# A change to a kernel

A Trainium2 kernel in Tile for eight cores. Each change is traced through the code before it is run; then its result is given, and at the end why.

## The inputs

From the reference program:

~~~python
kernel_name = 'mk_adj_resnorm_d2_adj_r2_282e44'
~~~

The reference program's inputs, by name, type and shape, before any split over the cores:

~~~text
x: bfloat16 [8, 1024, 128]
adj: bfloat16 [1024, 1024]
L0_gnn_W1: bfloat16 [128, 256]
L0_gnn_W2: bfloat16 [256, 512]
L0_gnn_W3: bfloat16 [512, 128]
L1_gnn_Wg0: bfloat16 [128, 128]
L1_gnn_bg0: bfloat16 [128]
L1_gnn_Wg1: bfloat16 [128, 128]
L1_gnn_bg1: bfloat16 [128]
L1_gnn_Wih: bfloat16 [4, 512, 128]
L1_gnn_Whh: bfloat16 [4, 512, 128]
L1_gnn_bih: bfloat16 [4, 512]
L1_gnn_bhh: bfloat16 [4, 512]
~~~

## The kernel

This version passes the check below.

~~~python
from contextlib import ExitStack
import concourse.bass as bass
import concourse.tile as tile
from concourse import mybir
from concourse.replica_groups import get_cc_xor_peer_info
ENG = mybir.EngineType
BF = mybir.dt.bfloat16
F32 = mybir.dt.float32
ACT = mybir.ActivationFunctionType
ALU = mybir.AluOpType
PSUM = bass.MemoryType.PSUM
P = 128
EPS = 1e-5
STREAMS = ((0, 384), (384, 768), (768, 1024))
GATES = (1, 0, 3, 2)
def input_shard_spec():
    return {"x": (("core_a", "core_b", "hbm"), None, None)}
def kernel(tc, ins, outs):
    nc = tc.nc
    out = outs[0]
    x, adj = ins["x"], ins["adj"]
    with (
        tc.tile_pool(name="const", bufs=1) as const,
        tc.tile_pool(name="work", bufs=2) as work,
        tc.tile_pool(name="cell", bufs=4) as cell,
    ):
        ones = const.tile([P, 512], BF, name="ones")
        nc.vector.memset(ones[:], 1.0)
        xs = const.tile([P, 8, P], BF, name="xs")
        for hf in range(2):
            nc.scalar.dma_start(
                out=xs[:, hf * 4:hf * 4 + 4, :], in_=x[0, hf * 512:hf * 512 + 512].rearrange("(t p) f -> p t f", p=P)
            )
        w1 = const.tile([P, 256], BF, name="w1")
        nc.scalar.dma_start(out=w1[:], in_=ins["L0_gnn_W1"][:, :])
        at = const.tile([P, 8, 1024], BF, name="at")
        wt = const.tile([P, 8, 1024], BF, name="wt")
        for nt in range(8):
            nc.sync.dma_start_transpose(
                out=at[:, :, nt * P:(nt + 1) * P], in_=adj[nt * P:(nt + 1) * P, :]
            )
        w2 = const.tile([P, 2, 512], BF, name="w2")
        nc.sync.dma_start(out=w2[:], in_=ins["L0_gnn_W2"].rearrange("(k p) h -> p k h", p=P))
        w3 = const.tile([P, 4, P], BF, name="w3")
        nc.sync.dma_start(out=w3[:], in_=ins["L0_gnn_W3"].rearrange("(k p) h -> p k h", p=P))
        wg = []
        for l in range(2):
            t = const.tile([P, P], BF, name=f"wg{l}")
            nc.sync.dma_start(out=t[:], in_=ins[f"L1_gnn_Wg{l}"][:, :])
            wg.append(t)
        bg0 = const.tile([P, P], BF, name="bg0")
        nc.sync.dma_start(out=bg0[:], in_=ins["L1_gnn_bg0"].rearrange("(o h) -> o h", o=1).to_broadcast([P, P]))
        bg1 = const.tile([P, P], BF, name="bg1")
        nc.gpsimd.memset(bg1[:], 0.0)
        nc.sync.dma_start(out=bg1[0:1, :], in_=ins["L1_gnn_bg1"].rearrange("(o h) -> o h", o=1))
        bg1_all = const.tile([P, P], BF, name="bg1_all")
        nc.sync.dma_start(out=bg1_all[:], in_=ins["L1_gnn_bg1"].rearrange("(o h) -> o h", o=1).to_broadcast([P, P]))
        wihT = const.tile([P, 1, 2048], BF, name="wihT")
        whhT = const.tile([P, 1, 1536], BF, name="whhT")
        nc.sync.dma_start_transpose(out=wihT[:], in_=ins["L1_gnn_Wih"].rearrange("s g h -> (s g) h"))
        nc.sync.dma_start_transpose(out=whhT[:], in_=ins["L1_gnn_Whh"][1:4].rearrange("s g h -> (s g) h"))
        bias = const.tile([P, 2048], BF, name="bias")
        nc.gpsimd.memset(bias[:], 0.0)
        nc.sync.dma_start(out=bias[0:1, :], in_=ins["L1_gnn_bih"].rearrange("(o s) g -> o (s g)", o=1))
        nc.sync.dma_start(out=bias[1:2, :], in_=ins["L1_gnn_bhh"].rearrange("(o s) g -> o (s g)", o=1))
        mhalf = const.tile([P, 8], F32, name="mhalf")
        nc.vector.memset(mhalf[:], -0.5)
        frac = const.tile([P, 1], BF, name="frac")
        nc.vector.memset(frac[:], 1.0 / P)
        ident = const.tile([P, P], BF, name="ident")
        nc.gpsimd.memset(ident[:], 1.0)
        nc.gpsimd.affine_select(
            out=ident[:], in_=ident[:], pattern=[[-1, P]], base=0, channel_multiplier=1,
            compare_op=ALU.is_equal, fill=0.0,
        )
        warm = work.tile([P, 1], BF, name="warm")
        nc.scalar.activation(warm[:], ones[:, 0:1], ACT.Sigmoid)
        mine = [const.tile([P, 2, P], BF, name=f"mine{i}") for i in range(4)]
        every = [const.tile([P, 8, 2, P], BF, name=f"every{i}") for i in range(4)]
        def centered(t, k, name):
            s = work.tile([P, k], F32, name="s" + name)
            for i in range(0, k, 2):
                nc.vector.tensor_reduce(
                    out=s[:, i:i + 2], in_=t[:, i:i + 2, :], axis=mybir.AxisListType.X, op=ALU.add, negate=True
                )
            nc.vector.tensor_scalar_mul(out=s[:], in0=s[:], scalar1=1.0 / P)
            c = const.tile([P, k, P], BF, name="c" + name)
            nc.gpsimd.tensor_tensor(
                out=c[:], in0=t[:], in1=s[:].rearrange("p (k o) -> p k o", o=1).to_broadcast([P, k, P]), op=ALU.add
            )
            return c
        yb = const.tile([P, 1024], BF, name="yb")
        sq = const.tile([P, 1024], BF, name="sq")
        u0 = const.tile([P, 8, P], BF, name="u0")
        rstd = const.tile([P, 8], F32, name="rstd")
        toss = const.tile([P, 2], F32, name="toss")
        h0T = const.tile([P, 1024], BF, name="h0T")
        u1 = const.tile([P, 8, P], BF, name="u1")
        x1T = const.tile([P, 1024], BF, name="x1T")
        epst = const.tile([P, 1], F32, name="epst")
        nc.vector.memset(epst[:], EPS)
        cmat = const.tile([P, P], BF, name="cmat")
        nc.gpsimd.tensor_scalar(out=cmat[:], in0=ident[:], scalar1=1.0 / P, scalar2=None, op0=ALU.subtract)
        H = const.tile([P, 1024], BF, name="H")
        last = const.tile([P, 256], BF, name="last")
        psum = ExitStack()
        banks = psum.enter_context(tc.tile_pool(name="banks", bufs=8, space=PSUM))
        if True:
            free = [banks.tile([P, 512], F32, name="bank") for _ in range(8)]
            a2p = [[free.pop(0) for nh in range(2)] for c in range(2)]
            def mm():
                free.append(free.pop(0))
                return free[-1]
            def take():
                return free.pop(0)
            ps = mm()
            for i in range(8):
                nc.tensor.matmul(ps[:], lhsT=ones[:, :P], rhs=ones[:], start=True, stop=True)
            h1 = const.tile([P, 8, 256], BF, name="h1")
            def layer2(i):
                for nh in range(i // 4 + 1):
                    hi = min(i + 1, nh * 4 + 4)
                    for c in range(2):
                        nc.tensor.matmul(
                            a2p[c][nh][:, :hi * P - nh * 512], lhsT=h1[:, i, c * P:(c + 1) * P],
                            rhs=wt[:, i, nh * 512:hi * P], start=i == nh * 4, stop=i == 7, skip_group_check=True,
                        )
                    if nh == i // 4:
                        for mt in range(i):
                            for c in range(2):
                                nc.tensor.matmul(
                                    a2p[c][nh][:, i * P - nh * 512:(i + 1) * P - nh * 512],
                                    lhsT=h1[:, mt, c * P:(c + 1) * P], rhs=wt[:, mt, i * P:(i + 1) * P],
                                    start=False, stop=False, skip_group_check=True,
                                )
            manual = ExitStack()
            manual.enter_context(tc.manual_schedule(engines={ENG.PE, ENG.Activation, ENG.DVE, ENG.Pool, ENG.SP}))
            a1s = [None] * 8
            def layer1(nt):
                ns = slice(nt * P, (nt + 1) * P)
                nc.vector.tensor_tensor(out=wt[:, :, ns], in0=at[:, :, ns], in1=at[:, :, ns], op=ALU.mult)
                ps = mm()
                for mt in range(8):
                    nc.tensor.matmul(ps[:, :P], lhsT=xs[:, mt, :], rhs=wt[:, mt, ns], start=mt == 0, stop=mt == 7)
                a1s[nt] = work.tile([P, P], BF, name="a1")
                nc.scalar.activation(a1s[nt][:], ps[:, :P], ACT.Copy)
            def expand1(nt):
                ps = mm()
                nc.tensor.matmul(ps[:, :256], lhsT=a1s[nt][:], rhs=w1[:], start=True, stop=True)
                nc.scalar.activation(h1[:, nt, :], ps[:, :256], ACT.Relu)
            for nt in range(8):
                layer1(nt)
                if nt:
                    expand1(nt - 1)
                if nt > 1:
                    layer2(nt - 2)
            expand1(7)
            layer2(6)
            layer2(7)
            xc = centered(xs, 8, "x")
            w3c = centered(w3, 4, "w")
            s3 = const.tile([P, 8, P], BF, name="s3")
            a2 = const.tile([P, 2, 1024], BF, name="a2")
            h2 = const.tile([P, 4, 1024], BF, name="h2")
            def evac_relu(eng, out, ps):
                if eng:
                    nc.vector.tensor_scalar_max(out=out, in0=ps, scalar1=0.0)
                else:
                    nc.scalar.activation(out, ps, ACT.Relu)
            def evac(eng, out, ps):
                if eng:
                    nc.vector.tensor_copy(out=out, in_=ps)
                else:
                    nc.scalar.activation(out, ps, ACT.Copy)
            def hidden(nh, hcs):
                ns = slice(nh * 512, nh * 512 + 512)
                for hc in hcs:
                    ps = mm()
                    for k in range(2):
                        nc.tensor.matmul(ps[:], lhsT=w2[:, k, hc * P:(hc + 1) * P], rhs=a2[:, k, ns], start=k == 0, stop=k == 1)
                    evac_relu(hc % 2, h2[:, hc, ns], ps[:])
            def support(nh):
                ps = mm()
                for q in range(4):
                    nt = nh * 4 + q
                    for k in range(4):
                        nc.tensor.matmul(
                            ps[:, q * P:(q + 1) * P], lhsT=h2[:, k, nt * P:(nt + 1) * P], rhs=w3c[:, k, :],
                            start=k == 0, stop=k == 3,
                        )
                evac(1 - nh, s3[:, nh * 4:nh * 4 + 4, :], ps[:].rearrange("p (a b) -> p a b", a=4))
            def aggregate(pt, lhs, w, lo, hi, mts, start=False):
                for mt in mts:
                    nc.tensor.matmul(
                        pt, lhsT=lhs[:, mt, :], rhs=w[:, mt, lo:hi], start=start and mt == 0, stop=mt == 7,
                        skip_group_check=True,
                    )
            for nh in range(2):
                for c in range(2):
                    evac(c, a2[:, c, nh * 512:nh * 512 + 512], a2p[c][nh][:])
            free += [t for pair in a2p for t in pair]
            hidden(0, range(4))
            hidden(1, range(4))
            support(0)
            support(1)
            nc.scalar.activation(toss[:, 0:1], s3[:, 4, 0:1], ACT.Sqrt, bias=epst[:], scale=0.0)
        yp = [None] * 4
        def third(nh, m0):
            for g in range(2):
                q = nh * 2 + g
                if m0 == 0:
                    yp[q] = mm()[:, :256]
                    for i in range(2):
                        nc.tensor.matmul(
                            yp[q][:, i * P:i * P + P], lhsT=xc[:, q * 2 + i, :], rhs=ident[:], start=i == 0, stop=False,
                            skip_group_check=True,
                        )
                aggregate(yp[q], s3, wt, q * 256, q * 256 + 256, range(m0, m0 + 4))
        def squares(q):
            nc.scalar.activation(sq[:, q * 256:q * 256 + 256], yp[q], ACT.Square)
        def plain(eng, q):
            evac(eng, yb[:, q * 256:q * 256 + 256], yp[q])
        def scale(nh):
            ts = slice(nh * 4, nh * 4 + 4)
            vp = mm()
            for q in range(4):
                lo = nh * 512 + q * P
                nc.tensor.matmul(vp[:, q:q + 1], lhsT=sq[:, lo:lo + P], rhs=frac[:], start=True, stop=True)
            nc.scalar.activation(rstd[:, ts], vp[:, :4], ACT.Sqrt, bias=epst[:])
            nc.vector.reciprocal(out=rstd[:, ts], in_=rstd[:, ts])
        def first_weights(nh):
            ps = mm()
            for q in range(4):
                lo = nh * 512 + q * P
                nc.tensor.matmul(ps[:, q * P:(q + 1) * P], lhsT=yb[:, lo:lo + P], rhs=wg[0][:], start=True, stop=True)
            for q in range(4):
                nt = nh * 4 + q
                nc.vector.scalar_tensor_tensor(
                    out=u0[:, nt, :], in0=ps[:, q * P:(q + 1) * P], scalar=rstd[:, nt:nt + 1], in1=bg0[:],
                    op0=ALU.mult, op1=ALU.add,
                )
        row = nc.dram_tensor("rstd_row", [1024], F32)
        rstd_all = const.tile([P, 1024], F32, name="rstd_all")
        def residual():
            nc.sync.dma_start(out=row[:].rearrange("(t p) -> p t", p=P), in_=rstd[:])
            nc.sync.dma_start(out=rstd_all[:], in_=row[:].rearrange("(o n) -> o n", o=1).to_broadcast([P, 1024]))
            nc.gpsimd.tensor_tensor(out=x1T[:], in0=yb[:], in1=rstd_all[:], op=ALU.mult)
        third(0, 0)
        third(0, 4)
        squares(0)
        plain(1, 1)
        squares(1)
        plain(1, 0)
        third(1, 0)
        scale(0)
        first_weights(0)
        third(1, 4)
        squares(2)
        squares(3)
        plain(0, 2)
        plain(1, 3)
        hp = [None] * 4
        def first(nh, m0, m1):
            for mt in range(m0, m1):
                for g in range(2):
                    q = nh * 2 + g
                    if mt == 0:
                        hp[q] = mm()[:, :256]
                    aggregate(hp[q], u0, at, q * 256, q * 256 + 256, (mt,), start=True)
        up = [None] * 4
        def second_bias(q):
            up[q] = mm()
            for i in range(2):
                nc.tensor.matmul(
                    up[q][:, i * P:i * P + P], lhsT=ones[:, :P], rhs=bg1[:], start=i == 0, stop=False,
                    skip_group_check=True,
                )
        def rectify(nh):
            for g in range(2):
                q = nh * 2 + g
                evac_relu(g, h0T[:, q * 256:q * 256 + 256], hp[q])
        def second_weights(nh):
            for g in range(2):
                q = nh * 2 + g
                plus = up[q] is None
                if plus:
                    up[q] = mm()
                for i in range(2):
                    nt = q * 2 + i
                    nc.tensor.matmul(
                        up[q][:, i * P:i * P + P], lhsT=h0T[:, nt * P:(nt + 1) * P], rhs=wg[1][:],
                        start=plus and i == 0, stop=True, skip_group_check=True,
                    )
                out, ps = u1[:, q * 2:q * 2 + 2, :], up[q][:, :256].rearrange("p (a b) -> p a b", a=2)
                if plus:
                    nc.vector.tensor_tensor(
                        out=out, in0=ps, in1=bg1_all[:].rearrange("p (o h) -> p o h", o=1).to_broadcast([P, 2, P]), op=ALU.add
                    )
                else:
                    evac(0, out, ps)
        first(0, 0, 4)
        scale(1)
        first_weights(1)
        residual()
        nc.scalar.activation(toss[:, 1:2], rstd[:, 4:5], ACT.Sigmoid)
        first(1, 0, 4)
        first(0, 4, 8)
        rectify(0)
        second_bias(1)
        first(1, 4, 7)
        second_weights(0)
        first(1, 7, 8)
        rectify(1)
        sp = [None] * 3
        def second(i, m0):
            lo, hi = STREAMS[i]
            if m0 == 0:
                sp[i] = take() if i == 2 else mm()
            aggregate(sp[i][:, :hi - lo], u1, at, lo, hi, range(m0, m0 + 4), start=m0 == 0)
        def settle(i, eng):
            lo, hi = STREAMS[i]
            evac_relu(eng, H[:, lo:hi], sp[i][:, :hi - lo])
        second(0, 0)
        second_weights(1)
        second(1, 0)
        slots = [(1, 0, q * 256, 256, {}) for q in range(4)]
        for p in (2, 3, 4):
            parts = STREAMS if p > 2 else [(q * 256, q * 256 + 256) for q in range(4)]
            states = [{} for _ in parts]
            slots += [(p, t, lo // p, hi // p - lo // p, st) for t in range(p) for (lo, hi), st in zip(parts, states)]
        last_slot = len(slots) - 1
        gate = [None] * len(slots)
        held = [None] * len(slots)
        tmp = [{} for _ in slots]
        def columns(i):
            p, t, w0, nw, _ = slots[i]
            return H[:, p * w0 + t:p * w0 + t + p * (nw - 1) + 1:p]
        def biases(i, first=True):
            p, t, w0, nw, _ = slots[i]
            if p == 1:
                held[i] = pair = [take() for _ in range(2)]
                view = pair[0].rearrange("p (a b) -> p a b", a=2)
                gate[i] = ([None, view[:, 0, :], view[:, 1, :], pair[1][:, :256]], view)
            else:
                held[i] = [take()]
                view = held[i][0].rearrange("p (a b) -> p a b", a=4)[:, :, :nw]
                gate[i] = ([view[:, s, :] for s in range(4)], view[:, 0 if t else 1:3, :])
            if first:
                for s in (0, 1, 2, 3)[t == 0:]:
                    bias_of(i, s)
        def bias_of(i, s):
            p, t, w0, nw, _ = slots[i]
            col = (p - 1) * 512 + GATES[s] * P
            nc.tensor.matmul(
                gate[i][0][s], lhsT=bias[:, col:col + P], rhs=ones[:, :nw], start=s == (t == 0) or (p == 1 and s == 3),
                stop=False, skip_group_check=True,
            )
        def inputs(i):
            p, t, w0, nw, _ = slots[i]
            late = held[i] is None
            if late:
                biases(i, False)
            for s in (0, 1, 2, 3)[t == 0:]:
                if late:
                    bias_of(i, s)
                col = (p - 1) * 512 + GATES[s] * P
                nc.tensor.matmul(
                    gate[i][0][s], lhsT=wihT[:, 0, col:col + P], rhs=columns(i), start=False, stop=t == 0,
                    skip_group_check=True,
                )
        def carried(i):
            p, t, w0, nw, st = slots[i]
            if t:
                for s in range(4):
                    col = (p - 2) * 512 + GATES[s] * P
                    nc.tensor.matmul(
                        gate[i][0][s], lhsT=whhT[:, 0, col:col + P], rhs=st["h"], start=False, stop=True,
                        skip_group_check=True,
                    )
        def gates(i):
            p, t, w0, nw, _ = slots[i]
            sg = tmp[i]["sg"] = cell.tile([P, 3, 256], BF, name="sg")
            gg = tmp[i]["gg"] = cell.tile([P, 256], BF, name="gg")
            nc.scalar.activation(sg[:, 0 if t else 1:3, :nw], gate[i][1], ACT.Sigmoid)
            nc.scalar.activation(gg[:, :nw], gate[i][0][3], ACT.Tanh)
            free.extend(held[i])
        def products(i):
            p, t, w0, nw, st = slots[i]
            sg, gg = tmp[i]["sg"], tmp[i]["gg"]
            c = tmp[i]["c"] = cell.tile([P, 256], BF, name="c")
            if t:
                fc = tmp[i]["fc"] = cell.tile([P, 256], BF, name="fc")
                ig = tmp[i]["ig"] = cell.tile([P, 256], BF, name="ig")
                nc.vector.tensor_tensor(out=fc[:, :nw], in0=sg[:, 0, :nw], in1=st["c"], op=ALU.mult)
                nc.vector.tensor_tensor(out=ig[:, :nw], in0=sg[:, 1, :nw], in1=gg[:, :nw], op=ALU.mult)
            else:
                nc.vector.tensor_tensor(out=c[:, :nw], in0=sg[:, 1, :nw], in1=gg[:, :nw], op=ALU.mult)
            st["c"] = c[:, :nw]
        def total(i):
            p, t, w0, nw, st = slots[i]
            if t:
                fc, ig = tmp[i]["fc"], tmp[i]["ig"]
                nc.vector.tensor_tensor(out=tmp[i]["c"][:, :nw], in0=fc[:, :nw], in1=ig[:, :nw], op=ALU.add)
        def squash(i):
            nw = slots[i][3]
            tmp[i]["tc"] = cell.tile([P, 256], BF, name="tc_")
            nc.scalar.activation(tmp[i]["tc"][:, :nw], tmp[i]["c"][:, :nw], ACT.Tanh)
        def output(i):
            p, t, w0, nw, st = slots[i]
            if t < p - 1:
                h = cell.tile([P, 256], BF, name="h")
                st["h"] = dst = h[:, :nw]
            else:
                dst = last[:, w0:w0 + nw] if p == 4 else columns(i)
            nc.vector.tensor_tensor(out=dst, in0=tmp[i]["sg"][:, 2, :nw], in1=tmp[i]["tc"][:, :nw], op=ALU.mult)
        zs, fin, mvs = [None] * 3, [None] * 5, [None] * 5
        def group(t, g):
            v = t[:].rearrange("p (a j q) -> p a q j", a=2, q=4)
            return v[:, :, 2, :] if g == 2 else v[:, g, 0:2, :]
        def quads(t, half):
            return t[:, half * 512:half * 512 + 512].rearrange("p (j q) -> p q j", q=4)
        def add_first(g):
            zs[g] = z = cell.tile([P, 2, 2, P], BF, name="z")
            nc.gpsimd.tensor_tensor(out=z[:, 0], in0=group(H, g), in1=group(x1T, g), op=ALU.add)
        def square_first(g):
            z = zs[g]
            nc.gpsimd.tensor_tensor(out=z[:, 1], in0=z[:, 0], in1=z[:, 0], op=ALU.mult)
        def rows_first(g):
            z = zs[g]
            ps = fin[g] = take().rearrange("p (a b) -> p a b", a=4)
            for r in range(2):
                nc.tensor.matmul(ps[:, r, :], lhsT=z[:, 0, r, :], rhs=cmat[:], start=True, stop=True)
            for r in range(2):
                for i in range(2):
                    nc.tensor.matmul(ps[:, 3, i * 4 + r:i * 4 + r + 1], lhsT=z[:, i, r, :], rhs=frac[:], start=True, stop=True)
        def variance_first(g):
            mv = mvs[g] = cell.tile([P, 4], F32, name="mv")
            ps = fin[g]
            nc.vector.tensor_copy(out=mv[:, :2], in_=ps[:, 3, 0:2])
            yield
            nc.vector.tensor_tensor(out=mv[:, :2], in0=mv[:, :2], in1=ps[:, 3, 0:2], op=ALU.mult)
            yield
            nc.vector.scalar_tensor_tensor(
                out=mv[:, :2], in0=ps[:, 3, 4:6], scalar=EPS, in1=mv[:, :2], op0=ALU.add, op1=ALU.subtract
            )
            yield
        def power(i, k):
            nc.gpsimd.tensor_tensor(out=mvs[i][:, :k], in0=mvs[i][:, :k], in1=mhalf[:, :k], op=ALU.pow)
        def scale_first(g):
            nc.vector.tensor_tensor(
                out=mine[g][:], in0=fin[g][:, 0:2, :],
                in1=mvs[g][:, :2].rearrange("p (a o) -> p a o", o=1).to_broadcast([P, 2, P]), op=ALU.mult,
            )
        def scale_third(half):
            nc.vector.tensor_scalar_mul(out=mine[2 + half][:, 0, :], in0=fin[2][:, half, :], scalar1=mvs[2][:, half:half + 1])
        def rows_last(half):
            ps = fin[3 + half] = take().rearrange("p (a b) -> p a b", a=4)
            nc.tensor.matmul(ps[:, 0, :], lhsT=quads(x1T, half)[:, 3, :], rhs=cmat[:], start=True, stop=False)
            nc.tensor.matmul(ps[:, 0, :], lhsT=last[:, half * P:half * P + P], rhs=cmat[:], start=False, stop=True)
        def variance_last(half):
            mvs[3 + half] = mv = cell.tile([P, 4], F32, name="mv")
            st = cell.tile([P, 6], F32, name="st")
            ag = cell.tile([P, 2], F32, name="ag")
            nc.vector.bn_stats(out=st[:], in_=fin[3 + half][:, 0, :])
            yield
            nc.vector.bn_aggr(out=ag[:], in_=st[:])
            yield
            if half:
                nc.scalar.activation(mv[:, 0:1], ag[:, 1:2], ACT.Sqrt, bias=epst[:])
                nc.vector.reciprocal(out=mv[:, 0:1], in_=mv[:, 0:1])
            else:
                nc.vector.tensor_scalar_add(out=mv[:, 0:1], in0=ag[:, 1:2], scalar1=EPS)
            yield
        def scale_last(half):
            nc.vector.tensor_scalar_mul(out=mine[2 + half][:, 1, :], in0=fin[3 + half][:, 0, :], scalar1=mvs[3 + half][:, 0:1])
        def gather(i):
            def dst(rk, half):
                t = out[rk].rearrange("r (h j q) f -> h j r q f", h=2, q=4)
                return t[half, :, :, 2:4] if i > 1 else t[half, :, :, 0:2]
            own, rest = mine[i], every[i]
            half = i % 2
            for j in {0: [0], 1: [1], 2: [2, 3], 3: []}[i]:
                nc.sync.dma_start(out=dst(slice(0, 1), j % 2)[:, 0], in_=mine[j][:])
            for arm in tc.SwitchCoreId([ENG.Pool, ENG.SP]):
                rk = arm.logical % 8
                if rk == 0:
                    if i == 0:
                        cc.wait_entry_barrier(synchronizes=[t[:] for t in every])
                    cc.wait_inc(cc.sems[i], 80, acquire=[rest[:, 1:8]])
                    nc.sync.dma_start(out=dst(slice(1, 8), half), in_=rest[:, 1:8])
                else:
                    peer = get_cc_xor_peer_info(arm.logical, rk, node_id_4=arm.node_id_4)
                    cc.remote_dma(
                        rest[:, rk], own[:], remote_sem=cc.sems[i], pid=peer.peer_pid,
                        routing_id=peer.peer_routing_id, dma_engine_mask=peer.peer_dma_mask,
                    )
        second(0, 4)
        settle(0, 1)
        second(1, 4)
        settle(1, 0)
        inputs(0)
        inputs(1)
        inputs(2)
        second(2, 0)
        second(2, 4)
        v = [variance_first(g) for g in range(3)]
        w = [variance_last(0), variance_last(1)]
        final = ExitStack()
        order = [0, 1, 2, 4, 3, 5, 6, 8, 7] + list(range(9, len(slots)))
        early = {10: [12, 13, 14], 11: [15], 12: [16, 17], 19: [21, 22, 23], 20: [24], 21: [25, 26]}
        behind = {1: [4], 2: [3], 4: [5], 3: [6, 8], 5: [9], 6: [7], 8: [10], 7: [11],
                  10: [12], 11: [13], 12: [14], 13: [15], 14: [16, 17], 15: [18], 16: [19], 17: [20],
                  19: [21], 20: [22], 21: [23], 22: [24], 23: [25, 26], 24: [27], 25: [28], 26: [29], 27: [30], 28: [31],
                  29: [32]}
        ready = set()
        def carry(i):
            if i not in ready:
                ready.add(i)
                carried(i)
        for n, i in enumerate(order):
            carry(i)
            gates(i)
            products(i)
            vs = {24: v[0], 25: v[1], 30: v[2]}.get(i)
            if i:
                squash(order[n - 1])
                if vs:
                    next(vs)
                output(order[n - 1])
                if vs:
                    next(vs)
            total(i)
            if i == 1:
                settle(2, 1)
                free.extend(sp[2:])
            if vs:
                next(vs)
            if i in (26, 27):
                scale_first(i - 26)
            if i in behind:
                carry(order[n + 1])
            for j in early.get(i, ()):
                biases(j)
            for j in behind.get(i, ()):
                inputs(j)
            if i == 20:
                cc = final.enter_context(
                    tc.collective(replica_groups=[list(range(8))], shared_outs=[t[:] for t in every], sems=4)
                )
                add_first(0)
                square_first(0)
            if i == 21:
                add_first(1)
                square_first(1)
            if i == 23:
                rows_first(0)
            if i == 24:
                power(0, 2)
                rows_first(1)
            if i == 25:
                power(1, 2)
            if i == 26:
                gather(0)
                add_first(2)
            if i == 27:
                gather(1)
                square_first(2)
            if i == 29:
                rows_first(2)
            if i == 30:
                power(2, 2)
            if i == 32:
                rows_last(0)
        squash(last_slot)
        next(w[0])
        next(w[0])
        output(last_slot)
        rows_last(1)
        next(w[0])
        power(3, 1)
        nc.scalar.activation(toss[:, 0:1], toss[:, 1:2], ACT.Sqrt, bias=epst[:], scale=0.0)
        scale_third(0)
        next(w[1])
        next(w[1])
        scale_third(1)
        scale_last(0)
        next(w[1])
        scale_last(1)
        gather(2)
        gather(3)
        final.close()
        manual.close()
        psum.close()
~~~

## The check

Each version is built for the chip and then run in the instruction-level simulator with its race detector on. The run must end, and the outputs must be finite and agree with the reference within bounds. A version can fail by a data race, a semaphore race, a deadlock, NaN or inf, wrong values, a read of memory that it has not written, or a refusal by the build. The simulator fills memory that was never written with NaN and refuses most reads of bytes that still belong to an earlier tile. Tile gives a tile its slot at its first write; tiles of one tag take their slots in the order in which the code first writes them, while other ready work may be reordered; a deadlock over slots is found when the kernel is built.

## Change 1, to the kernel above

~~~diff
--- before.py
+++ after.py
@@ -75,8 +75,8 @@
         )
         warm = work.tile([P, 1], BF, name="warm")
         nc.scalar.activation(warm[:], ones[:, 0:1], ACT.Sigmoid)
-        mine = [const.tile([P, 2, P], BF, name=f"mine{i}") for i in range(4)]
-        every = [const.tile([P, 8, 2, P], BF, name=f"every{i}") for i in range(4)]
+        mine = [const.tile([P, 2, P], BF, name=f"mine{i}") for i in range(5)]
+        every = [const.tile([P, 8, 2, P], BF, name=f"every{i}") for i in range(5)]
         def centered(t, k, name):
             s = work.tile([P, k], F32, name="s" + name)
             for i in range(0, k, 2):
@@ -413,7 +413,7 @@
             else:
                 dst = last[:, w0:w0 + nw] if p == 4 else columns(i)
             nc.vector.tensor_tensor(out=dst, in0=tmp[i]["sg"][:, 2, :nw], in1=tmp[i]["tc"][:, :nw], op=ALU.mult)
-        zs, fin, mvs = [None] * 3, [None] * 5, [None] * 5
+        zs, fin, mvs = [None] * 3, [None] * 6, [None] * 6
         def group(t, g):
             v = t[:].rearrange("p (a j q) -> p a q j", a=2, q=4)
             return v[:, :, 2, :] if g == 2 else v[:, g, 0:2, :]
@@ -425,75 +425,90 @@
         def square_first(g):
             z = zs[g]
             nc.gpsimd.tensor_tensor(out=z[:, 1], in0=z[:, 0], in1=z[:, 0], op=ALU.mult)
+        PARTS = ((0, 0), (96, 0), (160, 32))
         def rows_first(g):
-            z = zs[g]
+            z = zs[g][:].rearrange("p a b c -> p a (b c)")
             ps = fin[g] = take().rearrange("p (a b) -> p a b", a=4)
-            for r in range(2):
-                nc.tensor.matmul(ps[:, r, :], lhsT=z[:, 0, r, :], rhs=cmat[:], start=True, stop=True)
-            for r in range(2):
+            spans = [(w, 96) for w, _ in PARTS] if g == 2 else [(0, P), (P, P)]
+            for r, (w, k) in enumerate(spans):
+                nc.tensor.matmul(ps[:k, r, :], lhsT=z[:, 0, w:w + k], rhs=cmat[:], start=True, stop=True)
+            for r, (w, k) in enumerate(spans):
                 for i in range(2):
-                    nc.tensor.matmul(ps[:, 3, i * 4 + r:i * 4 + r + 1], lhsT=z[:, i, r, :], rhs=frac[:], start=True, stop=True)
+                    nc.tensor.matmul(ps[:k, 3, i * 4 + r:i * 4 + r + 1], lhsT=z[:, i, w:w + k], rhs=frac[:], start=True, stop=True)
         def variance_first(g):
-            mv = mvs[g] = cell.tile([P, 4], F32, name="mv")
-            ps = fin[g]
-            nc.vector.tensor_copy(out=mv[:, :2], in_=ps[:, 3, 0:2])
+            mvs[g] = cell.tile([P, 4], F32, name="mv")
+            k, n = (96, 3) if g == 2 else (P, 2)
+            mv, ps = mvs[g][:k, :n], fin[g][:k, 3]
+            nc.vector.tensor_copy(out=mv, in_=ps[:, 0:n])
             yield
-            nc.vector.tensor_tensor(out=mv[:, :2], in0=mv[:, :2], in1=ps[:, 3, 0:2], op=ALU.mult)
+            nc.vector.tensor_tensor(out=mv, in0=mv, in1=ps[:, 0:n], op=ALU.mult)
             yield
-            nc.vector.scalar_tensor_tensor(
-                out=mv[:, :2], in0=ps[:, 3, 4:6], scalar=EPS, in1=mv[:, :2], op0=ALU.add, op1=ALU.subtract
-            )
+            nc.vector.scalar_tensor_tensor(out=mv, in0=ps[:, 4:4 + n], scalar=EPS, in1=mv, op0=ALU.add, op1=ALU.subtract)
             yield
         def power(i, k):
-            nc.gpsimd.tensor_tensor(out=mvs[i][:, :k], in0=mvs[i][:, :k], in1=mhalf[:, :k], op=ALU.pow)
+            mv = mvs[i][:P if i < 2 else 96, :k]
+            nc.gpsimd.tensor_tensor(out=mv, in0=mv, in1=mhalf[:P if i < 2 else 96, :k], op=ALU.pow)
         def scale_first(g):
             nc.vector.tensor_tensor(
                 out=mine[g][:], in0=fin[g][:, 0:2, :],
                 in1=mvs[g][:, :2].rearrange("p (a o) -> p a o", o=1).to_broadcast([P, 2, P]), op=ALU.mult,
             )
-        def scale_third(half):
-            nc.vector.tensor_scalar_mul(out=mine[2 + half][:, 0, :], in0=fin[2][:, half, :], scalar1=mvs[2][:, half:half + 1])
-        def rows_last(half):
-            ps = fin[3 + half] = take().rearrange("p (a b) -> p a b", a=4)
-            nc.tensor.matmul(ps[:, 0, :], lhsT=quads(x1T, half)[:, 3, :], rhs=cmat[:], start=True, stop=False)
-            nc.tensor.matmul(ps[:, 0, :], lhsT=last[:, half * P:half * P + P], rhs=cmat[:], start=False, stop=True)
-        def variance_last(half):
-            mvs[3 + half] = mv = cell.tile([P, 4], F32, name="mv")
+        def scale_third(k):
+            nc.vector.tensor_scalar_mul(out=mine[2 + k][:96, 0, :], in0=fin[2][:96, k, :], scalar1=mvs[2][:96, k:k + 1])
+        def rows_last(k):
+            w = PARTS[k][0]
+            ps = fin[3 + k] = take().rearrange("p (a b) -> p a b", a=4)
+            nc.tensor.matmul(ps[:96, 0, :], lhsT=x1T[:, 4 * w + 3:4 * (w + 96):4], rhs=cmat[:], start=True, stop=False)
+            nc.tensor.matmul(ps[:96, 0, :], lhsT=last[:, w:w + 96], rhs=cmat[:], start=False, stop=True)
+        def variance_last(k):
+            mvs[3 + k] = cell.tile([P, 4], F32, name="mv")
+            mv = mvs[3 + k][:96, 0:1]
             st = cell.tile([P, 6], F32, name="st")
             ag = cell.tile([P, 2], F32, name="ag")
-            nc.vector.bn_stats(out=st[:], in_=fin[3 + half][:, 0, :])
+            nc.vector.bn_stats(out=st[:96], in_=fin[3 + k][:96, 0, :])
             yield
-            nc.vector.bn_aggr(out=ag[:], in_=st[:])
+            nc.vector.bn_aggr(out=ag[:96], in_=st[:96])
             yield
-            if half:
-                nc.scalar.activation(mv[:, 0:1], ag[:, 1:2], ACT.Sqrt, bias=epst[:])
-                nc.vector.reciprocal(out=mv[:, 0:1], in_=mv[:, 0:1])
+            if k == 2:
+                nc.scalar.activation(mv, ag[:96, 1:2], ACT.Sqrt, bias=epst[:96])
+                nc.vector.reciprocal(out=mv, in_=mv)
             else:
-                nc.vector.tensor_scalar_add(out=mv[:, 0:1], in0=ag[:, 1:2], scalar1=EPS)
+                nc.vector.tensor_scalar_add(out=mv, in0=ag[:96, 1:2], scalar1=EPS)
             yield
-        def scale_last(half):
-            nc.vector.tensor_scalar_mul(out=mine[2 + half][:, 1, :], in0=fin[3 + half][:, 0, :], scalar1=mvs[3 + half][:, 0:1])
+        def scale_last(k):
+            nc.vector.tensor_scalar_mul(out=mine[2 + k][:96, 1, :], in0=fin[3 + k][:96, 0, :], scalar1=mvs[3 + k][:96, 0:1])
         def gather(i):
-            def dst(rk, half):
-                t = out[rk].rearrange("r (h j q) f -> h j r q f", h=2, q=4)
-                return t[half, :, :, 2:4] if i > 1 else t[half, :, :, 0:2]
+            def dst(rk, i):
+                t = out[rk].rearrange("r (w q) f -> w r q f", q=4)
+                if i < 2:
+                    return t[i * P:i * P + P, :, 0:2]
+                w, off = PARTS[i - 2]
+                return t[w + off:w + 96, :, 2:4]
+            def rows(i):
+                return slice(0, P) if i < 2 else slice(PARTS[i - 2][1], 96)
             own, rest = mine[i], every[i]
-            half = i % 2
-            for j in {0: [0], 1: [1], 2: [2, 3], 3: []}[i]:
-                nc.sync.dma_start(out=dst(slice(0, 1), j % 2)[:, 0], in_=mine[j][:])
+            for j in (i,):
+                nc.sync.dma_start(out=dst(slice(0, 1), j)[:, 0], in_=mine[j][rows(j)])
             for arm in tc.SwitchCoreId([ENG.Pool, ENG.SP]):
                 rk = arm.logical % 8
                 if rk == 0:
                     if i == 0:
                         cc.wait_entry_barrier(synchronizes=[t[:] for t in every])
-                    cc.wait_inc(cc.sems[i], 80, acquire=[rest[:, 1:8]])
-                    nc.sync.dma_start(out=dst(slice(1, 8), half), in_=rest[:, 1:8])
+                    cc.wait_inc(cc.sems[i], 80, acquire=[rest[rows(i), 1:8]])
+                    nc.sync.dma_start(out=dst(slice(1, 8), i), in_=rest[rows(i), 1:8])
                 else:
                     peer = get_cc_xor_peer_info(arm.logical, rk, node_id_4=arm.node_id_4)
                     cc.remote_dma(
-                        rest[:, rk], own[:], remote_sem=cc.sems[i], pid=peer.peer_pid,
+                        rest[rows(i), rk], own[rows(i)], remote_sem=cc.sems[i], pid=peer.peer_pid,
                         routing_id=peer.peer_routing_id, dma_engine_mask=peer.peer_dma_mask,
+                        local_sem=cc.sems[5 + i],
                     )
+                    if i == 4:
+                        for j in range(5):
+                            cc.wait_inc(
+                                cc.sems[5 + j], bin(peer.peer_dma_mask).count("1"), acquire_for_writing=[mine[j][:]],
+                                block_collective=True,
+                            )
         second(0, 4)
         settle(0, 1)
         second(1, 4)
@@ -504,7 +519,7 @@
         second(2, 0)
         second(2, 4)
         v = [variance_first(g) for g in range(3)]
-        w = [variance_last(0), variance_last(1)]
+        w = [variance_last(k) for k in range(3)]
         final = ExitStack()
         order = [0, 1, 2, 4, 3, 5, 6, 8, 7] + list(range(9, len(slots)))
         early = {10: [12, 13, 14], 11: [15], 12: [16, 17], 19: [21, 22, 23], 20: [24], 21: [25, 26]}
@@ -521,7 +536,9 @@
             carry(i)
             gates(i)
             products(i)
-            vs = {24: v[0], 25: v[1], 30: v[2]}.get(i)
+            if i == last_slot:
+                next(w[0])
+            vs = {24: v[0], 25: v[1], 29: v[2]}.get(i)
             if i:
                 squash(order[n - 1])
                 if vs:
@@ -545,7 +562,7 @@
                 inputs(j)
             if i == 20:
                 cc = final.enter_context(
-                    tc.collective(replica_groups=[list(range(8))], shared_outs=[t[:] for t in every], sems=4)
+                    tc.collective(replica_groups=[list(range(8))], shared_outs=[t[:] for t in every], sems=10)
                 )
                 add_first(0)
                 square_first(0)
@@ -565,29 +582,37 @@
             if i == 27:
                 gather(1)
                 square_first(2)
+            if i == 28:
+                rows_first(2)
             if i == 29:
-                rows_first(2)
-            if i == 30:
-                power(2, 2)
+                power(2, 3)
+            if i == 31:
+                scale_third(0)
+                rows_last(0)
             if i == 32:
-                rows_last(0)
+                rows_last(1)
+                next(w[0])
+                next(w[0])
         squash(last_slot)
-        next(w[0])
-        next(w[0])
-        output(last_slot)
-        rows_last(1)
-        next(w[0])
         power(3, 1)
         nc.scalar.activation(toss[:, 0:1], toss[:, 1:2], ACT.Sqrt, bias=epst[:], scale=0.0)
-        scale_third(0)
+        next(w[1])
+        output(last_slot)
+        rows_last(2)
         next(w[1])
         next(w[1])
+        power(4, 1)
         scale_third(1)
         scale_last(0)
-        next(w[1])
+        gather(2)
+        next(w[2])
+        next(w[2])
         scale_last(1)
-        gather(2)
         gather(3)
+        scale_third(2)
+        next(w[2])
+        scale_last(2)
+        gather(4)
         final.close()
         manual.close()
         psum.close()
~~~

### Trace

1. Hunks in order.
 - `mine` and `every` grow from 4 to 5 tiles in `const`; `fin` and `mvs` grow from 5 to 6 entries.
 - `PARTS` is new. `rows_first(2)` makes three 96-row products instead of two of 128. `scale_third`, `rows_last`, `variance_last` and `scale_last` work on `[:96]`, and so do `variance_first` for `g == 2` and `power` for `i` from 2 on.
 - `gather(i)` has new `dst` and `rows`, one local store per call, `local_sem=cc.sems[5 + i]`, and five new waits at `i == 4`.
 - `w` has three generators. `v[2]` moves from slot 30 to 29. `sems=4` becomes 10.
 - `rows_first(2)` moves to 28, `power(2, 3)` to 29, `scale_third(0)` and `rows_last(0)` to 31, `rows_last(1)` to 32. The tail is reordered.

2. Do the windows cover 256 rows? `PARTS = ((0, 0), (96, 0), (160, 32))`. Part 0 computes 0..95 and part 1 computes 96..191. Part 2 computes 160..255 and stores from `w + off` = 192 to 255, which is partitions 32..95, as `rows(4)` gives. The stored sets 0..95, 96..191 and 192..255 are disjoint and complete. Writing 96 rows at 160 keeps every compute operand at partition 0; only DMAs start at 32.

3. Does the flattened `z` index the same rows? For g=2, `group` gives `v[:, :, 2, :]`, so `z[:, a]` is (half, j) and `(b c)` is w = half*128 + j. The old store used h and j in `(h j q)`, and the new one uses `(w q)` with the same w. For g<2, `spans` (0,128), (128,128) select `z[:, 0, r, :]` as before, and `t[i*P:i*P+P, :, 0:2]` is half i.

4. PSUM layout of `rows_first(2)`: the products fill column blocks 0, 1 and 2 (0..383). The means go to block 3 columns 0,1,2 and the squares to `i * 4 + r` = 4,5,6. `ps[:, 0:n]` and `ps[:, 4:4 + n]` with n=3 read exactly those. Each matmul is a whole group with start and stop, so clearing has_written bits of the bank loses no sum; the Trainium skill's PSUM page says `first_mm` clears bits and not data. M=96 writes partitions 0..95, and all readers use `[:96]`.

5. `rows_last(k)`: `x1T[:, 4 * w + 3:4 * (w + 96):4]`. For w=160 this is 643..1023 by 4, which is 96 elements, in bounds. `last[:, 160:256]` is 96 columns. The first matmul has start and no stop, the second stops, at the same region: one accumulation.

6. Is `last` written before each read? Slots: p=1 is 0..3, p=2 is 4..11, p=3 is 12..20, p=4 is 21..32. The final step is slots 30 (0..95), 31 (96..191) and 32 (192..255, nw=64). Iteration 31 runs `output(30)` before `rows_last(0)`. Iteration 32 runs `output(31)` before `rows_last(1)`. `rows_last(2)` follows `output(last_slot)` and needs 160..255, from slots 31 and 32. All written.

7. Can `take()` find an empty list? Entering the loop, 8 banks minus 6 for slots 0..2 minus `sp[2]` leaves 1.
 - After 0: 3. After 1: +2, +1 from `sp[2:]`, -1, giving 5. After 2: 5. After 4, 3, 5, 6, 8, 7: 5 each. After 9: 6.
 - After 10: 7-3=4. 11: 4. 12: 3. 13: 4. 14: 5. 15, 16, 17: 5. 18: 6. 19: 4. 20: 4. 21: 3. 22: 4.
 - 23: 5 less `rows_first(0)` is 4. 24: 3. 25, 26, 27: 3. 28: 4-1-1 with `rows_first(2)`: 4 is reached after the free, `inputs(31)` leaves 3, then 2. 29: 2. 30: 3. 31: 4-1=3. 32: 5-1=4, and the last take leaves 3.
 The list never empties. Taken `fin` banks are never put back, so no later gate overwrites them.

8. Generator order for v[2]: iteration 29 calls next three times, after `rows_first(2)` at the end of 28; `square_first(2)` was at 27 and `add_first(2)` at 26. The third next precedes `power(2, 3)` at 29. `scale_third(0)` at 31 reads `mvs[2][:96, 0:1]` after that.

9. Generators for w.
 - w[0]: bn_stats in iteration 32 before `squash`, on `fin[3]` from 31; bn_aggr and the EPS add at its end; then `power(3, 1)`, and `scale_last(0)` later.
 - w[1]: bn_stats on `fin[4]` before `output(last_slot)`, then aggregate and add, `power(4, 1)`, `scale_last(1)`.
 - w[2]: after `rows_last(2)`, two nexts, then Sqrt and reciprocal at the third (k == 2), `scale_last(2)`. It has no `power`, rightly.
 Every `mv` is a finished -1/2 power before its scale.

10. Slots of tag `mv`: six tiles in four slots. First writes go 0,1,2,3,4,5. `mvs[4]` needs slot of `mvs[0]`, last read by `scale_first(0)` at 26; `mvs[5]` needs that of `mvs[1]`, read at 27. Both precede in code, so no cycle. `st` and `ag` have three tiles, `z` three.

11. Operand rules: `tensor_tensor(out=mv, in0=mv, in1=ps[:, 0:n])` and the scalar_tensor_tensor each have one PSUM input, as the Trainium skill's PSUM page demands. Pool's `power` touches only SBUF. SBUF growth is 512 + 4096 bytes per partition, small.

12. Unwritten bytes in `mine[2..4]` and `every[2..4]`: partitions 96..127 are never written. Are they read? The local store uses `mine[j][rows(j)]`, the send uses `own[rows(i)]`, the final store `rest[rows(i), 1:8]`. No reader goes above 95. `acquire_for_writing=[mine[j][:]]` names the whole tile but is an ordering claim, not a load.

13. Each send after its data? `gather(2)` follows `scale_third(0)` and `scale_last(0)`; `gather(3)` follows `scale_third(1)` and `scale_last(1)`; `gather(4)` follows both for 2. The old `[2, 3]` pairing is gone, and `for j in (i,)` stores each once. Shapes: `dst(slice(0,1), 2)[:, 0]` is [96, 2, 128], as is the source; `dst(slice(1,8), 4)` is [64, 7, 2, 128].

14. Semaphores. Arrivals use `cc.sems[0..4]`, completions `cc.sems[5..9]`, ten in all. Each arrival semaphore expects 80 from seven senders; 80 is not a multiple of seven, so increments follow the per-peer engine mask (for example 3*16 + 4*8). The local wait uses the same mask's bit count, per peer. Is the count changed by fewer partitions? 96 and 64 both divide by 16 and by 8. The internals of `remote_dma` are not printed; nothing printed contradicts the count.

15. Can the new waits hang? They sit in the sender arms at `i == 4`, after all five sends have been issued in earlier calls and in this one. A sender's completion depends on no later instruction of rank 0. In its arm rank 0 waits for the entry barrier at `i == 0` and for arrivals, and senders do not wait for rank 0 between gathers. Each local semaphore has one send and one wait, so no other increment can satisfy it.

16. No fault was found. The riskiest new access is the local-completion wait, closed by `bin(peer.peer_dma_mask).count("1")` against one `local_sem=cc.sems[5 + i]` per send. Next is the overlapping third window, closed by `rows(4)` = 32..96 on every reader. The forecast is a pass, with the residue in unprinted rules of the remote transfer for 96 and 64 partitions.

Verdict before the run: it passes the check (chance of passing: 80 in 100).

### Result

The version passed the check.

## Why change 1 passed

A near version read memory that it had not written, or went out of bounds:

~~~text
concourse.bass_interp.WorkerFailure: Worker process crashed during simulation: 5 (exit code 1), 7 (exit code 1)
Worker 5 raised RuntimeError: Attempt to read data for sbuf tensor mine3_155 (id: 28) accessed memory that's partially uninitialized
(The other workers' errors are in this exception's `raised`, and on stderr.)
~~~

From that version to this one:

~~~diff
--- before.py
+++ after.py
@@ -488,5 +488,5 @@
                 return slice(0, P) if i < 2 else slice(PARTS[i - 2][1], 96)
             own, rest = mine[i], every[i]
-            for j in {0: [0], 1: [1], 2: [2, 3], 3: [4], 4: []}[i]:
+            for j in (i,):
                 nc.sync.dma_start(out=dst(slice(0, 1), j)[:, 0], in_=mine[j][rows(j)])
             for arm in tc.SwitchCoreId([ENG.Pool, ENG.SP]):
~~~

The place most easily broken is the local store in `gather`, because the changed tail finishes `mine[2]`, `mine[3]` and `mine[4]` one after another (`mine[0]` and `mine[1]` are filled inside the slot loop). It writes `scale_third(1)`, `scale_last(0)`, `gather(2)`, then `scale_last(1)`, `gather(3)`, then `scale_third(2)`, `scale_last(2)`, `gather(4)`. The line `for j in (i,):` makes each call store only the tile that has just been filled.

The near version had `2: [2, 3]`, so `gather(2)` also read `mine[3][rows(3)]`, partitions 0 to 95. At that point `scale_third(1)` had written `mine[3][:96, 0, :]`, but `scale_last(1)` had not yet written `mine[3][:96, 1, :]`. That is "partially uninitialized" on `mine3_155`; the message names the tensor but not the instruction, yet the loop over the local stores is the only line that differs from the version that passed, so that store is the reader. The same table's `3: [4]` would have stored `mine[4]` before either of its writes (not run that far).

In the kernel before the change `[2, 3]` was safe, since `scale_last(0)` and `scale_last(1)` both preceded `gather(2)`. The deciding rule comes from the stated check and the message: a read in program order before its write finds unwritten memory. Partitions above 95 of `mine[2]` to `mine[4]` stay unwritten, and `rows` keeps the stores and sends off them.

On a chip. No chip run of this version is shown, and a pass in the simulator leaves that open.

The trace in hindsight. The forecast was right. Step 13 decided it: it matched each gather to its two scales and noted the old pairing gone. Step 7 is false at its end: "32: 5-1=4, and the last take leaves 3". Iteration 31 leaves 3 banks, slot 32 returns one for 4, `rows_last(1)` leaves 3 and `rows_last(2)` leaves 2. The list still never empties. Step 14's "for example 3*16 + 4*8" rested on a guess about masks that are not printed. The result settles, for the simulator, its doubt about counts for 96 and 64 partitions. Step 15 closes the new waits soundly: as `block_collective=True` they are Pool waits, placed after the last send.

To carry over. When a change finishes tiles one by one and splits their stores over several calls, list for each call which tiles it reads and check that every part of each was written earlier in program order. A batching table that suited the old order may store a tile still half filled.
